# A change to a kernel

A Trainium2 kernel in raw Bass. Each change is traced through the code before it is run; then its result is given, and at the end why.

## The inputs

From the reference program:

~~~python
kernel_name = 'mk_prb_d1_jaxref_r8_7717f1'
~~~

The reference program's inputs, by name, type and shape:

~~~text
L0_attn_hidden_states: float32 [2, 512, 256]
L0_attn_q_w: float32 [256, 2048]
L0_attn_k_w: float32 [256, 2048]
L0_attn_v_w: float32 [256, 2048]
L0_attn_q_conv_w: float32 [2048, 4]
L0_attn_k_conv_w: float32 [2048, 4]
L0_attn_v_conv_w: float32 [2048, 4]
L0_attn_f_w1: float32 [256, 128]
L0_attn_f_w2: float32 [128, 2048]
L0_attn_b_w: float32 [256, 16]
L0_attn_A_log: float32 [16]
L0_attn_dt_bias: float32 [2048]
L0_attn_g_w1: float32 [256, 128]
L0_attn_g_w2: float32 [128, 2048]
L0_attn_g_b2: float32 [2048]
L0_attn_o_norm_w: float32 [128]
L0_attn_o_w: float32 [2048, 256]
L0_ffn_SU_ug: float32 [256]
L0_ffn_SU_dp: float32 [1024]
L0_ffn_Wscale_ug: float32 [2048]
L0_ffn_Wscale_dp: float32 [256]
L0_ffn_W_up: float32 [1024, 256]
L0_ffn_W_gate: float32 [1024, 256]
L0_ffn_W_down: float32 [256, 1024]
~~~

## The kernel

This version passes the check below. Parts that the changes do not touch are left out, as marked.

~~~python
from contextlib import ExitStack
import numpy as np
import concourse.bass as bass
from concourse import mybir
F32 = mybir.dt.float32
U32 = mybir.dt.uint32
ALU = mybir.AluOpType
ACT = mybir.ActivationFunctionType
AX_X = mybir.AxisListType.X
P = 128
BATCH, SEQ, D = 2, 512, 256
HEADS = 16
TOK = BATCH * SEQ
NCH = TOK // P
CPB = SEQ // P
KT = D // P
INTER = 1024
FT = INTER // P
TAPS = 4
LEVELS = 7
LOW = 3
SUB = 1 << LOW
HIGH = LEVELS - LOW
C_MASK = 2 * P
C_SPREAD = C_MASK + 64 * LEVELS
C_BLOCK = C_SPREAD + SUB * P
C_STEP = C_BLOCK + P // SUB
CST_COLS = C_STEP + SUB
EPS_LN, EPS_L2, EPS_NORM = 1e-5, 1e-6, 1e-5
A_Q, A_K, A_F2, A_C = 0, KT * P, 2 * KT * P, 2 * KT * P + P
A_COLS = A_C + 16
B_V, B_G2, B_C = 0, KT * P, KT * P + P
B_COLS = B_C + 16
SUB_STEPS = 4 + 2 * (SUB - 1)
SC_PER_HEAD = LEVELS + 2
PJ_PREP, PJ_LEVEL, PJ_SCAN = 5, 3, 3
def wait(eng, sem, value):
    if isinstance(value, int) and value <= 0:
        return
    eng.wait_ge(sem, value)
def scaled_count(level):
    return 2 + 3 * level
def setup_block(nc, io, sb, ps, names):
    sem = {n: names.enter_context(nc.semaphore("setup_" + n)) for n in (
# ... lines 45 to 48 left out
    acc, xnT, lv, kq = sb["acc"], sb["xnT"], sb["lv"], sb["kq"]
# ... lines 50 to 71 left out
    def xn_tile(c):
        return xn[c // 4][:, (c % 4) * D:(c % 4 + 1) * D]
    with nc.Block() as block:
# ... lines 75 to 84 left out
        def _(pool):
            pool.wait_ge(sem["var"], NCH)
            pool.tensor_tensor(rstd_all, var_eps, sb["powers"][:, 0:NCH], ALU.pow).then_inc(sem["rstd"], 1)
        @block.scalar
        def _(act):
            act.dma_start(ffc[:, 0:288], io["ffn_consts"]).then_inc(sem["ffn_const_loaded"], 16)
            act.dma_start(wd[0][:, :], io["w_down"]).then_inc(sem["down_loaded"], 16)
            for c in range(NCH):
                act.wait_ge(sem["xn_T"], c + 1)
                act.activation(xnT[:, :, c * P:(c + 1) * P],
                               ps[:, 512 * c:512 * c + 2 * P].rearrange("p (k t) -> p k t", k=KT),
                               ACT.Copy).then_inc(sem["xn_T_copied"], 1)
            for n, dst in enumerate((sb["f1T"], sb["g1T"])):
                act.wait_ge(sem["shared"], n + 1)
                act.activation(dst[:, :], ps[:, 1024 * n:1024 * n + 1024], ACT.Copy).then_inc(sem["shared_copied"], 1)
            act.wait_ge(sem["shared"], 3)
            act.activation(beta_tmp, ps[:, 2048:2176], ACT.Exp, scale=-1.0).then_inc(sem["beta_exp"], 1)
            for k in range(KT):
                act.wait_ge(sem["x_had"], k + 1)
                act.activation(x_had[:, k, :], ps[:, 1024 * k:1024 * (k + 1)], ACT.Copy).then_inc(sem["x_had_copied"], 1)
            act.wait_ge(sem["w_scaled"], 1)
            for f in range(FT):
# ... lines 107 to 109 left out
                act.activation(silu_t[f % 2][:, :], ps[:, 2048 * (f % 2):2048 * (f % 2) + 1024], ACT.Silu,
                               scale=wsc16[:, FT + f:FT + f + 1]).then_inc(sem["silu"], 1)
        @block.vector
        def _(dve):
# ... lines 114 to 160 left out
                dve.wait_ge(sem["silu"], f + 1)
# ... lines 162 to 229 left out
def heads_block(nc, io, sb, ps, names):
    def new(*ns):
        for n in ns:
            sem[n] = names.enter_context(nc.semaphore(n))
    sem = {}
    new("a_rows_loaded0", "a_rows_loaded1", "b_rows_loaded0", "b_rows_loaded1", "c_rows_loaded0", "c_rows_loaded1",
        "zeroed", "stored")
    new("q_proj", "k_proj", "v_proj", "gate_proj", "g_proj", "ssq_ready", "ssk_ready", "vT_ready", "oT_ready",
        "out_ready", "scores_ready", "spread_ready", "tt_ready", "x_ready", "r_prod", "p1_ready", "u_ready", "o_ready", "ds_ready")
    new("pj_free", "sc_free")
# ... lines 240 to 248 left out
    block_mask, step_mask = cst[:, C_BLOCK:C_BLOCK + P // SUB], cst[:, C_STEP:C_STEP + SUB]
    xnT, f1T, g1T, acc = sb["xnT"], sb["f1T"], sb["g1T"], sb["acc"]
    k_s, kq, aq, r_t, k_hat, vn, g_sig = (sb[n] for n in ("k", "kq", "aq", "r_t", "k_hat", "vn", "g_sig"))
    q_s, a_s, v_s, o_raw, oT = (sb[n] for n in ("q", "a", "v", "o_raw", "oT"))
    r_c = sb["r_c"][:, :].rearrange("p (c i) -> p c i", c=NCH)
# ... lines 254 to 256 left out
    state, rhs, u_s = sb["state"], sb["rhs"], sb["u"]
    wa, wb, wc = sb["wa"], sb["wb"], sb["wc"]
    tiny = sb["tiny"]
    nk = [tiny[:, 64 * n:64 * n + 8] for n in range(2)]
# ... lines 261 to 269 left out
    def by_chunk(ap):
        return ap.rearrange("p (c i) -> p c i", c=NCH)
# ... lines 272 to 274 left out
    at_low = by_chunk(lv[:, 2 * HIGH * TOK:(2 * HIGH + 1) * TOK])
    raw = [lv[:, (2 * HIGH + 1 + n) * TOK:(2 * HIGH + 2 + n) * TOK] for n in range(2)]
    bc = lv[:, (2 * HIGH + 3) * TOK:(2 * HIGH + 3) * TOK + 512]
    bc_a = bc[:, 0:(SUB - 1) * NCH * (SUB + 1)].rearrange("p (m c i) -> p m c i", m=SUB - 1, c=NCH)
# ... lines 279 to 288 left out
    def halves(ap, l, half):
        return ap.rearrange("p (n two s) -> p n two s", two=2, s=1 << l)[:, :, half, :]
    def chunk_halves(ap, l, half):
        return ap.rearrange("p c (n two s) -> p c n two s", two=2, s=1 << l)[:, :, :, half, :]
    def packed(ap, l):
        return ap.rearrange("p c (n s) -> p c n s", s=1 << l)
    def tot_at(l):
        if l == 0:
            return a_s[:, :]
        at = 1024 - (2048 >> l)
        return tot[:, at:at + (1024 >> l)]
    def each(ap):
        return ap.unsqueeze(2).broadcast_to([P, NCH, P])
# ... lines 302 to 321 left out
    def num(head):
        return 2 * head[0] + head[1]
    with nc.Block() as block:
        @block.sync
        def _(sp):
            def loads(i, b, m, s):
                def known(value):
                    return value if isinstance(value, int) else sp.snap(value)
                def counts(h):
                    return bass.ds(known(h * P), P), known(h - 1), known(h + 1)
                ready_b = counts(num(b)) if b else None
                ready_m = counts(num(m)) if m else None
                if b:
# ... lines 335 to 338 left out
                    wait(sp, sem["z_relu"], used)
                    sp.dma_start(wa[b[1]][:, :], io["rows_a"][at, :]).then_inc(sem[f"a_rows_loaded{b[1]}"], 16)
                if m:
                    at, used, after = ready_m
                    wait(sp, sem["gate_ready"], used)
                    wait(sp, sem["v_silu"], used)
                    sp.dma_start(wb[m[1]][:, :], io["rows_b"][at, :]).then_inc(sem[f"b_rows_loaded{m[1]}"], 16)
                    wait(sp, sem["v_proj"], after)
                    sp.dma_start(wc[m[1]][:, :], io["o_w"][at, :]).then_inc(sem[f"c_rows_loaded{m[1]}"], 16)
# ... lines 348 to 353 left out
        def _(pool):
            for l in range(LOW, LEVELS):
                pool.memset(at_b[l], 0.0).then_inc(sem["zeroed"], 1)
                pool.memset(x_b[l], 0.0).then_inc(sem["zeroed"], 1)
            pool.memset(at_low, 0.0).then_inc(sem["zeroed"], 1)
            def body(i, b, m, s):
                def query_root():
                    pool.wait_ge(sem["ssq_step"], num(b) + 1)
                    wait(pool, sem["rq_ready"], 2 * (num(b) - 1))
                    pool.tensor_tensor(rq[b[1]], ssq_e, inv_root, ALU.pow).then_inc(sem["rq_root"], 1)
                def key_root():
                    pool.wait_ge(sem["ssk_step"], 2 * num(b) + 1)
                    wait(pool, sem["vn_ready"], num(b) - 1)
                    pool.tensor_tensor(nk[b[1]], ssk_e, root, ALU.pow).then_inc(sem["nk_root"], 1)
                def output_root():
                    pool.wait_ge(sem["norm_step"], 4 * num(s) + 3)
                    pool.tensor_tensor(rr, ms, inv_root, ALU.pow).then_inc(sem["norm_root"], 1)
                def first_scales():
                    h, p = num(m), m[1]
                    kk, qq = kq[p][:, 0:TOK], kq[p][:, TOK:2 * TOK]
                    wait(pool, sem["o_ready"], 4 * (h - 1))
                    wait(pool, sem["p1_ready"], 3 * (h - 1))
                    wait(pool, sem["k_silu"], h + 1)
                    wait(pool, sem["q_silu"], h + 1)
                    wait(pool, sem["a_ready"], h + 1)
                    pool.tensor_tensor(kk, k_s[p][:, :], a_s[:, :], ALU.mult).then_inc(sem["scaled"], 1)
                    pool.tensor_tensor(qq, q_s[:, :], a_s[:, :], ALU.mult).then_inc(sem["scaled"], 1)
                def scale(l):
                    h, p = num(m), m[1]
                    before = tot_at(l - 1).rearrange("p (n two) -> p n two", two=2)
                    n = TOK >> l
                    pool.wait_ge(sem["scores_ready"], SC_PER_HEAD * h + l + 1)
                    if l == 1:
                        pool.wait_ge(sem["k_sq"], h + 1)
                    pool.wait_ge(sem["scaled"], 23 * h + scaled_count(l - 1))
                    both = kq[p][:, :].rearrange("p (w n two s) -> p w n two s", w=2, two=2, s=1 << (l - 1))[:, :, :, 1, :]
                    pool.tensor_tensor(both, both, before[:, :, 0].unsqueeze(1).unsqueeze(3)
                                       .broadcast_to([P, 2, n, 1 << (l - 1)]), ALU.mult).then_inc(sem["scaled"], 1)
                    first = halves(k_s[p][:, :], l - 1, 0)
                    pool.tensor_tensor(first, first, before[:, :, 1].unsqueeze(2)
                                       .broadcast_to([P, n, 1 << (l - 1)]), ALU.mult).then_inc(sem["scaled"], 1)
                    if l == LEVELS:
                        wait(pool, sem["s_ready"], 5 * (h - 1))
                    after = totc[p] if l == LEVELS else tot_at(l)
                    pool.tensor_tensor(after, before[:, :, 0], before[:, :, 1], ALU.mult).then_inc(sem["scaled"], 1)
                def spread_blocks():
                    h, p = num(m), m[1]
                    wait(pool, sem["u_ready"], 4 * (h - 1))
                    pool.wait_ge(sem["sub_step"], SUB_STEPS * (h + 1))
                    nb = P // SUB
                    pool.tensor_tensor(r_t[p][:, :].rearrange("p (c n i) -> p c n i", c=NCH, n=nb),
                                       r_c.unsqueeze(2).broadcast_to([P, NCH, nb, SUB]),
                                       block_mask.unsqueeze(1).unsqueeze(3).broadcast_to([P, NCH, nb, SUB]),
                                       ALU.mult).then_inc(sem["r_spread"], 1)
                if m:
                    first_scales()
                    for l in (1, 2, 3, 4):
                        scale(l)
                if b:
                    query_root()
                if m:
                    spread_blocks()
                    scale(5)
                if b:
                    key_root()
                if m:
                    scale(6)
                    scale(7)
                if s:
                    output_root()
            iterations(pool, body)
        @block.tensor
        def _(pe):
            def body(i, b, m, s):
                use = [0]
                hb, hm, hs = (num(x) if x else None for x in (b, m, s))
                def take_pj():
                    wait(pe, sem["pj_free"], pj_before(i, use[0]))
                    use[0] += 1
                def project(w, src, kts, done):
                    take_pj()
                    for n in range(BATCH):
                        for k in range(kts):
                            last = pe.matmul(pj[:, SEQ * n:SEQ * (n + 1)], w[:, P * k:P * (k + 1)],
                                             src[:, k, SEQ * n:SEQ * (n + 1)] if kts > 1
                                             else src[:, SEQ * n:SEQ * (n + 1)],
                                             start=(k == 0), stop=(k == kts - 1))
                    last.then_inc(done, 1)
                def scores(l):
                    p = m[1]
                    if l < 0:
                        pe.wait_ge(sem["k_silu"], hm + 1)
                        pe.wait_ge(sem["q_silu"], hm + 1)
                    else:
                        pe.wait_ge(sem["scaled"], 23 * hm + scaled_count(l))
                    wait(pe, sem["sc_free"], SC_PER_HEAD * hm + l + 1)
                    for c in range(NCH):
                        if l < 0:
                            moving = q_s[:, c * P:(c + 1) * P]
                        else:
                            moving = kq[p][:, :].rearrange("p (w c i) -> p w c i", w=2, c=NCH)[:, :, c, :]\
                                .rearrange("p w (n two s) -> p w n two s", two=2, s=1 << l)[:, :, :, 1, :]
                        last = pe.matmul(sc[:, c * P:(c + 1) * P], k_s[p][:, c * P:(c + 1) * P], moving,
                                         start=True, stop=True)
                    last.then_inc(sem["scores_ready"], 1)
                def spread():
                    pe.wait_ge(sem["atc_ready"], hm + 1)
                    pe.wait_ge(sem["c_ready"], hm + 1)
                    wait(pe, sem["xb_ready"], HIGH * hm)
                    wide = NCH * (SUB + 1)
                    for n in range(SUB):
                        rows = cst[:, C_SPREAD + P * n:C_SPREAD + P * (n + 1)]
                        if n < SUB - 1:
                            pe.matmul(x_p[:, wide * n:wide * (n + 1)], rows, atc, start=True, stop=True)
                        else:
                            last = pe.matmul(x_p[:, wide * n:wide * n + NCH], rows, atc[:, :, SUB],
                                             start=True, stop=True)
                    last.then_inc(sem["spread_ready"], 1)
                def turn_t(l):
                    n = l - LOW
                    if n == 0:
                        pe.wait_ge(sem["r_spread"], hm + 1)
                        pe.wait_ge(sem["bc_ready"], hm + 1)
                        wait(pe, sem["r_updated"], HIGH * hm)
                    else:
                        pe.wait_ge(sem["r_updated"], HIGH * hm + n)
                        pe.wait_ge(sem["xb_ready"], HIGH * hm + n)
                    for c in range(NCH):
                        last = pe.transpose(tt_p[:, c * P:(c + 1) * P], r_t[m[1]][:, c * P:(c + 1) * P], ident)
                    last.then_inc(sem["tt_ready"], 1)
                def x_product(l):
                    n = l - LOW
                    pe.wait_ge(sem["at_ready"], HIGH * hm + n + 1)
                    pe.wait_ge(sem["tc_ready"], HIGH * hm + n + 1)
                    for c in range(NCH):
                        last = pe.matmul(x_p[:, 64 * c:64 * (c + 1)], at_b[l][:, c, :], t_c[:, 64 * c:64 * (c + 1)],
                                         start=True, stop=True)
                    last.then_inc(sem["x_ready"], 1)
                def r_product(l):
                    pe.wait_ge(sem["xb_ready"], HIGH * hm + l - LOW + 1)
                    for c in range(NCH):
                        last = pe.matmul(ru_p[:, 64 * c:64 * (c + 1)], x_b[l][:, c, :],
                                         halves(r_t[m[1]][:, c * P:(c + 1) * P], l, 1), start=True, stop=True)
                    last.then_inc(sem["r_prod"], 1)
                def scan_state(c):
                    p = s[1]
                    pe.wait_ge(sem["s_ready"], 5 * hs + 2 * c - 1)
                    for n in range(BATCH):
                        at = (n * CPB + c) * P
                        last = pe.matmul(seq_a[:, n * P:(n + 1) * P], kq[p][:, at:at + P],
                                         state[c % 2][:, n * P:(n + 1) * P], start=True, stop=True)
                    last.then_inc(sem["p1_ready"], 1)
                def scan_u(c):
                    p = s[1]
                    if c == 0:
                        pe.wait_ge(sem["vn_ready"], hs + 1)
                        pe.wait_ge(sem["r_updated"], HIGH * (hs + 1))
                    else:
                        pe.wait_ge(sem["rhs_ready"], 3 * hs + c)
                    wait(pe, sem["o_copied"], 4 * hs + c)
                    for n in range(BATCH):
                        cc = n * CPB + c
                        rows = vn[p][:, cc * P:(cc + 1) * P] if c == 0 else rhs[:, n * P:(n + 1) * P]
                        last = pe.matmul(seq_b[:, n * P:(n + 1) * P], r_t[p][:, cc * P:(cc + 1) * P], rows,
                                         start=True, stop=True)
                    last.then_inc(sem["u_ready"], 1)
                def scan_out(c):
                    p = s[1]
                    pe.wait_ge(sem["ub_ready"], 4 * hs + c + 1)
                    if c == 0:
                        pe.wait_ge(sem["khat_ready"], hs + 1)
                        pe.wait_ge(sem["aq_ready"], (LEVELS + 1) * (hs + 1))
                    if c < CPB - 1:
                        for n in range(BATCH):
                            cc = n * CPB + c
                            last = pe.matmul(seq_a[:, n * P:(n + 1) * P], k_hat[p][:, cc * P:(cc + 1) * P],
                                             u_s[:, n * P:(n + 1) * P], start=True, stop=True)
                        last.then_inc(sem["ds_ready"], 1)
                    for n in range(BATCH):
                        cc = n * CPB + c
                        last = pe.matmul(seq_b[:, n * P:(n + 1) * P], aq[p][:, cc * P:(cc + 1) * P],
                                         u_s[:, n * P:(n + 1) * P], start=True, stop=(c == 0))
                        if c > 0:
                            last = pe.matmul(seq_b[:, n * P:(n + 1) * P], kq[p][:, TOK + cc * P:TOK + (cc + 1) * P],
                                             state[c % 2][:, n * P:(n + 1) * P], start=False, stop=True)
                    last.then_inc(sem["o_ready"], 1)
                def sums_of_squares(squared, done):
                    take_pj()
                    pe.wait_ge(squared, hb + 1)
                    for c in range(NCH):
                        last = pe.matmul(pj[:, c:c + 1], d[3][:, c * P:(c + 1) * P], sb["ones"][:, 0:1],
                                         start=True, stop=True)
                    last.then_inc(done, 1)
                def turn(src, dst, done):
                    for c in range(NCH):
                        last = pe.transpose(dst[:, c * P:(c + 1) * P], src[:, c * P:(c + 1) * P], ident)
                    last.then_inc(done, 1)
                def turn_v():
                    take_pj()
                    pe.wait_ge(sem["v_silu"], hm + 1)
                    turn(v_s, pj, sem["vT_ready"])
                def turn_o():
                    take_pj()
                    pe.wait_ge(sem["on_ready"], hs + 1)
                    turn(o_raw, pj, sem["oT_ready"])
                def turn_keys():
                    pe.wait_ge(sem["scaled"], 23 * (hm + 1))
                    pe.wait_ge(sem["sc_free"], SC_PER_HEAD * hm + LEVELS + 1)
                    turn(k_s[m[1]], sc, sem["scores_ready"])
                def out_product(half):
                    p = s[1]
                    take_pj()
                    if half == 0:
                        pe.wait_ge(sem["ot_gated"], hs + 1)
                        pe.wait_ge(sem[f"c_rows_loaded{p}"], 16 * (s[0] + 1))
                    for c in range(4):
                        cc = 4 * half + c
                        last = pe.matmul(pj[:, D * c:D * (c + 1)], oT[:, cc * P:(cc + 1) * P], wc[p][:, :],
                                         start=True, stop=True)
                    last.then_inc(sem["out_ready"], 1)
                if m:
                    scores(-1)
                    scores(0)
                if s:
                    scan_u(0)
                if b:
                    pe.wait_ge(sem[f"a_rows_loaded{b[1]}"], 16 * (b[0] + 1))
                    project(wa[b[1]][:, A_Q:], xnT, KT, sem["q_proj"])
                if m:
                    scores(1)
                if s:
                    scan_out(0)
                if b:
                    project(wa[b[1]][:, A_K:], xnT, KT, sem["k_proj"])
                if m:
                    scores(2)
                if s:
                    scan_state(1)
                if m:
                    pe.wait_ge(sem[f"b_rows_loaded{m[1]}"], 16 * (m[0] + 1))
                    project(wb[m[1]][:, B_V:], xnT, KT, sem["v_proj"])
                    spread()
                if s:
                    scan_u(1)
                if m:
                    scores(3)
                    project(wb[m[1]][:, B_G2:], g1T, 1, sem["gate_proj"])
                if s:
                    scan_out(1)
                if b:
                    sums_of_squares(sem["q_sq"], sem["ssq_ready"])
                if m:
                    scores(4)
                if s:
                    scan_state(2)
                if b:
                    sums_of_squares(sem["k_sq"], sem["ssk_ready"])
                if s:
                    scan_u(2)
                if m:
                    scores(5)
                if b:
                    project(wa[b[1]][:, A_F2:], f1T, 1, sem["g_proj"])
                if s:
                    scan_out(2)
                if m:
                    turn_t(3)
                    scores(6)
                if s:
                    scan_state(3)
                if m:
                    x_product(3)
                if s:
                    scan_u(3)
                if m:
                    turn_v()
                    r_product(3)
                if s:
                    scan_out(3)
                if m:
                    turn_t(4)
                    x_product(4)
                    r_product(4)
                    turn_keys()
                    turn_t(5)
                    x_product(5)
                if s:
                    turn_o()
                if m:
                    r_product(5)
                if s:
                    out_product(0)
                if m:
                    turn_t(6)
                    x_product(6)
                if s:
                    out_product(1)
                if m:
                    r_product(6)
            iterations(pe, body)
        @block.scalar
        def _(act):
            def body(i, b, m, s):
                hb, hm, hs = (num(x) if x else None for x in (b, m, s))
                def out_of_pj(name, dst, w, buf, h):
                    act.wait_ge(sem[name + "_proj"], h + 1)
                    act.activation(dst[:, :], pj, ACT.Copy, scale=w).then_inc(sem[name + "_tap0"], 1)
                    act.activation(buf, pj, ACT.Copy).then_inc(sem[name + "_raw"], 1)
                    act.wait_ge(sem[name + "_raw"], h + 1)
                    act.sem_inc(sem["pj_free"], 1)
                def q_out():
                    wait(act, sem["scaled"], 23 * (hb - 1) + 2)
                    wait(act, sem["scores_ready"], SC_PER_HEAD * (hb - 1) + 1)
                    wait(act, sem["q_sq"], hb)
                    wait(act, sem["v_taps"], 3 * (hb - 1))
                    act.wait_ge(sem[f"a_rows_loaded{b[1]}"], 16 * (b[0] + 1))
                    out_of_pj("q", q_s, wa[b[1]][:, A_C + 3:A_C + 4], raw[0], hb)
                def k_out():
                    wait(act, sem["scores_ready"], SC_PER_HEAD * (hb - 1))
                    wait(act, sem["k_taps"], 3 * hb)
                    out_of_pj("k", k_s[b[1]], wa[b[1]][:, A_C + 7:A_C + 8], raw[1], hb)
                def v_out():
                    wait(act, sem["vT_ready"], hm)
                    act.wait_ge(sem[f"b_rows_loaded{m[1]}"], 16 * (m[0] + 1))
                    wait(act, sem["q_taps"], 3 * (hm + 2) if b else 3 * (hm + 1))
                    out_of_pj("v", v_s, wb[m[1]][:, B_C + 3:B_C + 4], raw[0], hm)
                def silu(name, buf, h):
                    act.wait_ge(sem[name + "_taps"], 3 * (h + 1))
                    act.activation(buf[:, :], buf[:, :], ACT.Silu).then_inc(sem[name + "_silu"], 1)
                def square(src, done, silued, free):
                    act.wait_ge(silued, hb + 1)
                    wait(act, *free)
                    act.activation(d[3][:, :], src[:, :], ACT.Square).then_inc(done, 1)
                def gate():
                    act.wait_ge(sem["gate_proj"], hm + 1)
                    act.activation(half_gb, wb[m[1]][:, B_C + 4:B_C + 5], ACT.Copy, scale=0.5)\
                       .then_inc(sem["gate_tanh"], 1)
                    act.wait_ge(sem["gate_tanh"], 2 * hm + 1)
                    wait(act, sem["ot_gated"], hm - 1)
                    act.activation(g_sig[m[1]][:, :], pj, ACT.Tanh, bias=half_gb, scale=0.5)\
                       .then_inc(sem["gate_tanh"], 1)
                    act.wait_ge(sem["gate_tanh"], 2 * hm + 2)
                    act.sem_inc(sem["pj_free"], 1)
                def decay_abs():
                    act.wait_ge(sem["g_proj"], hb + 1)
                    wait(act, sem["z_step"], 3 * hb)
                    act.activation(d[0][:, :], pj, ACT.Abs, bias=wa[b[1]][:, A_C + 8:A_C + 9])\
                       .then_inc(sem["z_abs"], 1)
                def decay_exp():
                    wait(act, sem["a_ready"], hb)
                    act.activation(a_scale, wa[b[1]][:, A_C + 9:A_C + 10], ACT.Exp).then_inc(sem["a_scale"], 1)
                    act.wait_ge(sem["z_abs"], hb + 1)
                    act.activation(d[1][:, :], d[0][:, :], ACT.Exp, scale=-1.0).then_inc(sem["z_exp"], 1)
                def decay_ln():
                    act.wait_ge(sem["z_w"], hb + 1)
                    act.wait_ge(sem["ssk_ready"], hb + 1)
                    act.activation(d[3][:, :], d[0][:, :], ACT.Ln).then_inc(sem["z_ln"], 1)
                def decay_out():
                    act.wait_ge(sem["z_step"], 3 * hb + 3)
                    wait(act, sem["scaled"], 23 * (hb - 1) + scaled_count(1))
                    act.wait_ge(sem["a_scale"], hb + 1)
                    act.activation(a_s[:, :], d[1][:, :], ACT.Exp, scale=a_scale).then_inc(sem["a_ready"], 1)
                def u_out(c):
                    act.wait_ge(sem["u_ready"], 4 * hs + c + 1)
                    wait(act, sem["o_ready"], 4 * hs + c)
                    wait(act, sem["ds_ready"], 3 * hs + min(c, CPB - 1))
                    act.activation(u_s[:, :], seq_b, ACT.Copy).then_inc(sem["ub_ready"], 1)
                def o_out(c):
                    act.wait_ge(sem["o_ready"], 4 * hs + c + 1)
                    if c == 0:
                        wait(act, sem["oT_ready"], hs)
                    act.activation(o_raw[:, :].rearrange("p (b c v) -> p b c v", b=BATCH, c=CPB)[:, :, c, :],
                                   seq_b.rearrange("p (b v) -> p b v", b=BATCH), ACT.Copy)\
                       .then_inc(sem["o_copied"], 1)
                def o_square():
                    act.wait_ge(sem["o_copied"], 4 * hs + 4)
                    wait(act, sem["out_ready"], 2 * hs)
                    act.activation(oT[:, :], o_raw[:, :], ACT.Square).then_inc(sem["o_sq"], 1)
                def spread_out():
                    act.wait_ge(sem["spread_ready"], hm + 1)
                    wait(act, sem["sub_step"], SUB_STEPS * hm)
                    act.activation(bc, x_p, ACT.Copy).then_inc(sem["bc_ready"], 1)
                def t_out(l):
                    act.wait_ge(sem["tt_ready"], HIGH * hm + l - LOW + 1)
                    wait(act, sem["x_ready"], HIGH * hm + l - LOW)
                    act.activation(packed(t_c.rearrange("p (c i) -> p c i", c=NCH), l),
                                   chunk_halves(by_chunk(tt_p), l, 0), ACT.Copy).then_inc(sem["tc_ready"], 1)
                def x_out(l):
                    act.wait_ge(sem["x_ready"], HIGH * hm + l - LOW + 1)
                    if isinstance(hm, int) and hm == 0 and l == LOW:
                        act.wait_ge(sem["zeroed"], 2 * HIGH + 1)
                    wait(act, sem["r_prod"], HIGH * (hm - 1) + l - LOW + 1)
                    act.activation(chunk_halves(x_b[l], l, 0),
                                   packed(x_p.rearrange("p (c i) -> p c i", c=NCH), l), ACT.Copy)\
                       .then_inc(sem["xb_ready"], 1)
                def keys_out():
                    act.wait_ge(sem["scores_ready"], SC_PER_HEAD * (hm + 1))
                    wait(act, sem["ds_ready"], 3 * (hm - 1))
                    act.activation(k_hat[m[1]][:, :], sc, ACT.Copy).then_inc(sem["khat_ready"], 1)
                    act.wait_ge(sem["khat_ready"], hm + 1)
                    act.sem_inc(sem["sc_free"], 1)
                if s:
                    u_out(0)
                if b:
                    q_out()
                if s:
                    o_out(0)
                if b:
                    k_out()
                    silu("q", q_s, hb)
                    square(q_s, sem["q_sq"], sem["q_silu"], (sem["z_step"], 3 * hb))
                if m:
                    v_out()
                    spread_out()
                if s:
                    u_out(1)
                if b:
                    silu("k", k_s[b[1]], hb)
                if m:
                    gate()
                if s:
                    o_out(1)
                if b:
                    square(k_s[b[1]], sem["k_sq"], sem["k_silu"], (sem["ssq_ready"], hb + 1))
                if s:
                    u_out(2)
                if m:
                    silu("v", v_s, hm)
                if b:
                    decay_abs()
                if s:
                    o_out(2)
                if m:
                    t_out(3)
                    x_out(3)
                if s:
                    u_out(3)
                if b:
                    decay_exp()
                if s:
                    o_out(3)
                    o_square()
                if m:
                    t_out(4)
                    x_out(4)
                if b:
                    decay_ln()
                if m:
                    t_out(5)
                    x_out(5)
                    keys_out()
                if b:
                    decay_out()
                if m:
                    t_out(6)
                    x_out(6)
            iterations(act, body)
        @block.vector
        def _(dve):
            def body(i, b, m, s):
                hb, hm, hs = (num(x) if x else None for x in (b, m, s))
                def conv(name, dst, src, w, at, h, ns):
                    for n in ns:
                        if n == 1:
                            dve.wait_ge(sem[name + "_tap0"], h + 1)
                            dve.wait_ge(sem[name + "_raw"], h + 1)
                        else:
                            dve.wait_ge(sem[name + "_taps"], 3 * h + n - 1)
                        y = dst[:, :].rearrange("p (b t) -> p b t", b=BATCH)[:, :, n:]
                        x = src.rearrange("p (b t) -> p b t", b=BATCH)[:, :, 0:SEQ - n]
                        dve.scalar_tensor_tensor(y, x, w[:, at + TAPS - 1 - n:at + TAPS - n], y, ALU.mult, ALU.add)\
                           .then_inc(sem[name + "_taps"], 1)
                def query_factors():
                    p = m[1]
# ... lines 828 to 833 left out
                def diagonal():
# ... lines 835 to 840 left out
                    dve.sem_inc(sem["sc_free"], 1)
                def level_masks(l):
                    p = m[1]
                    mask = masks[l].unsqueeze(1).broadcast_to([P, NCH, 64])
                    keys, queries = by_chunk(sc)[:, :, 0:64], by_chunk(sc)[:, :, 64:128]
                    dve.wait_ge(sem["scores_ready"], SC_PER_HEAD * hm + l + 2)
                    if isinstance(hm, int) and hm == 0 and l == 0:
                        dve.wait_ge(sem["zeroed"], 2 * HIGH + 1)
                    dve.wait_ge(sem["aq_ready"], (LEVELS + 1) * hm + l + 1)
                    if l < LOW:
                        wait(dve, sem["atc_ready"], hm)
                        dve.sem_inc(sem["low_masks_begun"], 1)
                        dve.copy_predicated(chunk_halves(at_low, l, 1), packed(mask.bitcast(U32), l),
                                            packed(keys, l)).then_inc(sem["at_low_ready"], 1)
                    else:
                        wait(dve, sem["x_ready"], HIGH * (hm - 1) + l - LOW + 1)
                        dve.tensor_tensor(chunk_halves(at_b[l], l, 1), packed(keys, l), packed(mask, l), ALU.mult)\
                           .then_inc(sem["at_ready"], 1)
                    dve.copy_predicated(chunk_halves(by_chunk(aq[p][:, :]), l, 1), packed(mask.bitcast(U32), l),
                                        packed(queries, l)).then_inc(sem["aq_ready"], 1)
                    if l < LOW:
                        dve.wait_ge(sem["at_low_ready"], LOW * hm + l + 1)
                    else:
                        dve.wait_ge(sem["at_ready"], HIGH * hm + l - LOW + 1)
                    dve.wait_ge(sem["aq_ready"], (LEVELS + 1) * hm + l + 2)
                    dve.sem_inc(sem["sc_free"], 1)
                def gather_low():
                    dve.wait_ge(sem["at_low_ready"], LOW * (hm + 1))
                    wait(dve, sem["spread_ready"], hm)
                    dve.tensor_reduce(atc[:, :, 0:SUB], at_low.rearrange("p c (n i) -> p c i n", i=SUB), AX_X,
                                      ALU.add).then_inc(sem["atc_ready"], 1)
                def substitute(ns):
                    if ns[0] == 0:
                        dve.wait_ge(sem["bc_ready"], hm + 1)
                        wait(dve, sem["r_spread"], hm)
                        c_low = bc_a[:, :, :, SUB].rearrange("p m c -> p c m")
                        dve.tensor_tensor(scaled_a[:, :, :, 0:SUB - 1], bc_a[:, :, :, 0:SUB - 1],
                                          c_low.unsqueeze(1).broadcast_to([P, SUB - 1, NCH, SUB - 1]), ALU.mult)\
                           .then_inc(sem["sub_step"], 1)
                        dve.tensor_tensor(scaled_a[:, :, :, SUB - 1], bc_a[:, :, :, SUB - 1],
                                          bc_last.rearrange("p c one -> p one c").broadcast_to([P, SUB - 1, NCH]),
                                          ALU.mult).then_inc(sem["sub_step"], 1)
                        dve.tensor_tensor(r_c[:, :, 0:SUB - 1], c_low,
                                          step_mask[:, 0:SUB - 1].unsqueeze(1).broadcast_to([P, NCH, SUB - 1]),
                                          ALU.mult).then_inc(sem["sub_step"], 1)
                        dve.tensor_tensor(r_c[:, :, SUB - 1:SUB], bc_last,
                                          step_mask[:, SUB - 1:SUB].unsqueeze(1).broadcast_to([P, NCH, 1]),
                                          ALU.mult).then_inc(sem["sub_step"], 1)
                    for n in ns:
                        left = SUB - 1 - n
                        dve.wait_ge(sem["sub_step"], SUB_STEPS * hm + 4 + 2 * n)
                        dve.tensor_tensor(sub_tmp[:, :, n + 1:], scaled_a[:, n, :, n + 1:],
                                          r_c[:, :, n:n + 1].broadcast_to([P, NCH, left]), ALU.mult)\
                           .then_inc(sem["sub_step"], 1)
                        dve.wait_ge(sem["sub_step"], SUB_STEPS * hm + 5 + 2 * n)
                        dve.tensor_tensor(r_c[:, :, n + 1:], r_c[:, :, n + 1:], sub_tmp[:, :, n + 1:], ALU.subtract)\
                           .then_inc(sem["sub_step"], 1)
                def update_r(l):
                    dve.wait_ge(sem["r_prod"], HIGH * hm + l - LOW + 1)
                    r = chunk_halves(by_chunk(r_t[m[1]][:, :]), l, 1)
                    dve.tensor_tensor(r, r, packed(ru_p.rearrange("p (c i) -> p c i", c=NCH), l),
                                      ALU.subtract).then_inc(sem["r_updated"], 1)
                def right_side(c):
                    dve.wait_ge(sem["p1_ready"], 3 * hs + c)
                    wait(dve, sem["u_ready"], 4 * hs + c)
                    dve.tensor_tensor(rhs[:, :].rearrange("p (b v) -> p b v", b=BATCH),
                                      vn[s[1]][:, :].rearrange("p (b c v) -> p b c v", b=BATCH, c=CPB)[:, :, c, :],
                                      seq_a.rearrange("p (b v) -> p b v", b=BATCH), ALU.subtract)\
                       .then_inc(sem["rhs_ready"], 1)
                def next_state(c):
                    dve.wait_ge(sem["ds_ready"], 3 * hs + c + 1)
                    wait(dve, sem["o_ready"], 4 * hs + c)
                    nxt = state[(c + 1) % 2]
                    if c == 0:
                        dve.tensor_copy(nxt[:, :], seq_a).then_inc(sem["s_ready"], 1)
                    else:
                        for n in range(BATCH):
                            cc = n * CPB + c
                            dve.scalar_tensor_tensor(nxt[:, n * P:(n + 1) * P], state[c % 2][:, n * P:(n + 1) * P],
                                                     totc[s[1]][:, cc:cc + 1], seq_a[:, n * P:(n + 1) * P],
                                                     ALU.mult, ALU.add).then_inc(sem["s_ready"], 1)
                def query_sums():
                    dve.wait_ge(sem["ssq_ready"], hb + 1)
                    wait(dve, sem["rq_root"], hb)
                    dve.tensor_scalar(ssq_e, pj[:, 0:NCH], EPS_L2, None, ALU.add).then_inc(sem["ssq_step"], 1)
                    dve.wait_ge(sem["ssq_step"], hb + 1)
                    dve.sem_inc(sem["pj_free"], 1)
# ... lines 928 to 938 left out
                def gate():
                    dve.wait_ge(sem["gate_tanh"], 2 * hm + 2)
                    dve.tensor_scalar(g_sig[m[1]][:, :], g_sig[m[1]][:, :], hw[:, 0:1], hw[:, 0:1], ALU.mult,
                                      ALU.add).then_inc(sem["gate_ready"], 1)
                def relu_of_z():
                    dve.wait_ge(sem["z_abs"], hb + 1)
                    dve.tensor_scalar(d[2][:, :], pj, wa[b[1]][:, A_C + 8:A_C + 9], 0.0, ALU.add, ALU.max)\
                       .then_inc(sem["z_relu"], 1)
                    dve.wait_ge(sem["z_relu"], hb + 1)
                    dve.sem_inc(sem["pj_free"], 1)
                def one_plus_x():
                    dve.wait_ge(sem["z_exp"], hb + 1)
                    dve.tensor_scalar(d[0][:, :], d[1][:, :], 1.0, None, ALU.add).then_inc(sem["z_w"], 1)
                    dve.wait_ge(sem["z_w"], hb + 1)
                    dve.scalar_tensor_tensor(d[1][:, :], d[0][:, :], 1.0, d[1][:, :], ALU.subtract, ALU.subtract)\
                       .then_inc(sem["z_step"], 1)
                def minus_softplus():
                    dve.wait_ge(sem["z_ln"], hb + 1)
                    dve.wait_ge(sem["z_step"], 3 * hb + 1)
                    dve.tensor_tensor(d[1][:, :], d[1][:, :], d[3][:, :], ALU.subtract).then_inc(sem["z_step"], 1)
                    dve.wait_ge(sem["z_step"], 3 * hb + 2)
                    dve.tensor_tensor(d[1][:, :], d[1][:, :], d[2][:, :], ALU.subtract).then_inc(sem["z_step"], 1)
                def scaled_v():
                    dve.wait_ge(sem["vT_ready"], hm + 1)
                    dve.wait_ge(sem["nk_root"], hm + 1)
                    wait(dve, sem["rhs_ready"], 3 * (hm - 1))
                    wait(dve, sem["u_ready"], 4 * (hm - 1))
                    dve.tensor_tensor(by_chunk(vn[m[1]][:, :]), by_chunk(pj), each(nk[m[1]]), ALU.mult)\
                       .then_inc(sem["vn_ready"], 1)
                    dve.wait_ge(sem["vn_ready"], hm + 1)
                    dve.sem_inc(sem["pj_free"], 1)
                def norm_sums():
                    dve.wait_ge(sem["o_sq"], hs + 1)
                    dve.tensor_reduce(sso, by_chunk(oT[:, :]), AX_X, ALU.add).then_inc(sem["norm_step"], 1)
                    dve.wait_ge(sem["norm_step"], 4 * hs + 1)
                    dve.wait_ge(sem["rq_ready"], 2 * hs + 2)
                    wait(dve, sem["norm_root"], hs)
                    dve.tensor_tensor(ms, sso, rq2[s[1]], ALU.mult).then_inc(sem["norm_step"], 1)
                    dve.wait_ge(sem["norm_step"], 4 * hs + 2)
                    dve.tensor_scalar(ms, ms, EPS_NORM, None, ALU.add).then_inc(sem["norm_step"], 1)
                def normalize():
                    dve.wait_ge(sem["norm_root"], hs + 1)
                    dve.tensor_tensor(rs, rr, rqd[s[1]], ALU.mult).then_inc(sem["norm_step"], 1)
                    dve.wait_ge(sem["norm_step"], 4 * hs + 4)
                    dve.tensor_tensor(by_chunk(o_raw[:, :]), by_chunk(o_raw[:, :]), each(rs), ALU.mult)\
                       .then_inc(sem["on_ready"], 1)
                def gated():
                    dve.wait_ge(sem["oT_ready"], hs + 1)
                    dve.wait_ge(sem["gate_ready"], hs + 1)
                    dve.tensor_tensor(oT[:, :], pj, g_sig[s[1]][:, :], ALU.mult).then_inc(sem["ot_gated"], 1)
                    dve.wait_ge(sem["ot_gated"], hs + 1)
                    dve.sem_inc(sem["pj_free"], 1)
                def add_out(half):
                    dve.wait_ge(sem["out_ready"], 2 * hs + half + 1)
                    part = acc[:, 4 * half:4 * half + 4, :]
                    dve.tensor_tensor(part, part, pj.rearrange("p (c d) -> p c d", c=4), ALU.add)\
                       .then_inc(sem["acc_added"], 1)
                    dve.wait_ge(sem["acc_added"], 2 * hs + half + 1)
                    dve.sem_inc(sem["pj_free"], 1)
                if m:
                    query_factors()
                    diagonal()
                    level_masks(0)
                if b:
                    conv("q", q_s, raw[0], wa[b[1]], A_C, hb, (1, 2))
                if m:
                    level_masks(1)
                if s:
                    next_state(0)
                if b:
                    conv("q", q_s, raw[0], wa[b[1]], A_C, hb, (3,))
                    conv("k", k_s[b[1]], raw[1], wa[b[1]], A_C + 4, hb, (1,))
                if m:
                    level_masks(2)
                    gather_low()
                if s:
                    right_side(1)
                if b:
                    conv("k", k_s[b[1]], raw[1], wa[b[1]], A_C + 4, hb, (2, 3))
                if m:
                    conv("v", v_s, raw[0], wb[m[1]], B_C, hm, (1,))
                    substitute((0, 1))
                    level_masks(3)
                if s:
                    next_state(1)
                if m:
                    substitute((2, 3, 4, 5, 6))
                    conv("v", v_s, raw[0], wb[m[1]], B_C, hm, (2,))
                if b:
                    query_sums()
                if m:
                    level_masks(4)
                if s:
                    right_side(2)
                if b:
                    key_sums()
                if m:
                    conv("v", v_s, raw[0], wb[m[1]], B_C, hm, (3,))
                    gate()
                    level_masks(5)
                if b:
                    relu_of_z()
                if s:
                    next_state(2)
                if m:
                    level_masks(6)
                if s:
                    right_side(3)
                if m:
                    scaled_v()
                    update_r(3)
                if b:
                    one_plus_x()
                if s:
                    norm_sums()
                if m:
                    update_r(4)
                if s:
                    normalize()
                if b:
                    minus_softplus()
                if s:
                    gated()
                if m:
                    update_r(5)
                if s:
                    add_out(0)
                    add_out(1)
                if m:
                    update_r(6)
            iterations(dve, body)
def build(nc, io):
    with ExitStack() as ctx:
        def buf(name, cols):
            return ctx.enter_context(nc.sbuf_tensor(name, [P, cols], F32))
        def pair(name, cols):
            return [buf(f"{name}{n}", cols) for n in range(2)]
        sb = {
            "xnT": ctx.enter_context(nc.sbuf_tensor("xnT", [P, KT, TOK], F32)),
            "acc": ctx.enter_context(nc.sbuf_tensor("acc", [P, NCH, D], F32)),
            "f1T": buf("f1T", TOK), "g1T": buf("g1T", TOK),
            "lv": buf("level_matrices", 14 * TOK),
            "k": pair("k", TOK), "kq": pair("kq", 2 * TOK), "aq": pair("aq", TOK), "r_t": pair("r_t", TOK),
            "k_hat": pair("k_hat", TOK), "vn": pair("vn", TOK), "g_sig": pair("g_sig", TOK),
            "q": buf("q", TOK), "a": buf("a", TOK), "v": buf("v", TOK),
            "r_c": buf("r_c", NCH * SUB), "sub_tmp": buf("sub_tmp", NCH * SUB), "atc": buf("atc", NCH * (SUB + 1)),
            "o_raw": buf("o_raw", TOK), "oT": buf("oT", TOK),
            "d": [buf(f"d{n}", TOK) for n in range(4)],
            "state": pair("state", BATCH * P), "rhs": buf("rhs", BATCH * P), "u": buf("u", BATCH * P),
            "wa": pair("wa", A_COLS), "wb": pair("wb", B_COLS), "wc": pair("wc", D),
            "cst": buf("cst", CST_COLS), "beta": buf("beta", P), "hw": buf("hw", 1),
            "ones": buf("ones", 2), "tiny": buf("tiny", 178), "powers": buf("powers", 2 * NCH),
        }
        ps = ctx.enter_context(nc.psum_tensor("ps", [P, 4096], F32))
        fills_set = ctx.enter_context(nc.semaphore("fills_set"))
        nc.gpsimd.memset(sb["ones"][:, :], 1.0).then_inc(fills_set, 1)
        nc.gpsimd.memset(sb["powers"][:, 0:NCH], -0.5).then_inc(fills_set, 1)
        nc.gpsimd.memset(sb["powers"][:, NCH:2 * NCH], 0.5).then_inc(fills_set, 1)
        nc.gpsimd.wait_ge(fills_set, 3)
        setup_block(nc, io, sb, ps, ctx)
        heads_block(nc, io, sb, ps, ctx)
def shape_constants():
    h = np.ones((1, 1), np.float32)
    while h.shape[0] < P:
# ... lines 1103 to 1114 left out
def kernel(**inputs):
# ... lines 1116 to 1119 left out
    def k_tiles(w):
        return w.reshape(KT, P, -1).transpose(1, 0, 2)
    def by_head(w):
        return w.reshape(KT, P, HEADS, P).transpose(2, 1, 0, 3).reshape(HEADS, P, KT * P)
    def rank(w):
        return w.reshape(P, HEADS, P).transpose(1, 0, 2)
    def per_channel(w):
        return w.reshape(HEADS, P, -1)
    def fill(n):
        return np.zeros((HEADS, P, n), np.float32)
# ... lines 1130 to 1150 left out
    for name, v in arrays.items():
        v = np.ascontiguousarray(v)
        feed["in_" + name] = v
        io[name] = nc.dram_tensor("in_" + name, v.shape, F32, kind="ExternalInput").ap()
    io["out"] = nc.dram_tensor("out", [TOK, D], F32, kind="ExternalOutput").ap()
# ... lines 1156 to 1159 left out
~~~

## The check

Each version is built for the chip and then run in the instruction-level simulator with its race detector on. The run must end, and the outputs must be finite and agree with the reference within bounds. A version can fail by a data race, a semaphore race, a deadlock, NaN or inf, wrong values, a read of memory that it has not written, or a refusal by the build. The simulator fills memory that was never written with NaN and refuses most reads of bytes that still belong to an earlier tile.

## Change 1, to the kernel above

~~~diff
--- before.py
+++ after.py
@@ -407,17 +407,16 @@
                                        ALU.mult).then_inc(sem["r_spread"], 1)
                 if m:
                     first_scales()
-                    for l in (1, 2, 3, 4):
+                    for l in (1, 2, 3, 4, 5):
                         scale(l)
+                    spread_blocks()
                 if b:
                     query_root()
                 if m:
-                    spread_blocks()
-                    scale(5)
+                    scale(6)
                 if b:
                     key_root()
                 if m:
-                    scale(6)
                     scale(7)
                 if s:
                     output_root()
@@ -573,31 +572,31 @@
                     last.then_inc(sem["out_ready"], 1)
                 if m:
                     scores(-1)
-                    scores(0)
                 if s:
                     scan_u(0)
                 if b:
                     pe.wait_ge(sem[f"a_rows_loaded{b[1]}"], 16 * (b[0] + 1))
                     project(wa[b[1]][:, A_Q:], xnT, KT, sem["q_proj"])
                 if m:
+                    scores(0)
+                if s:
+                    scan_out(0)
+                if b:
+                    project(wa[b[1]][:, A_K:], xnT, KT, sem["k_proj"])
+                if m:
                     scores(1)
-                if s:
-                    scan_out(0)
-                if b:
-                    project(wa[b[1]][:, A_K:], xnT, KT, sem["k_proj"])
-                if m:
-                    scores(2)
                 if s:
                     scan_state(1)
                 if m:
                     pe.wait_ge(sem[f"b_rows_loaded{m[1]}"], 16 * (m[0] + 1))
                     project(wb[m[1]][:, B_V:], xnT, KT, sem["v_proj"])
+                    scores(2)
+                if s:
+                    scan_u(1)
+                if m:
+                    project(wb[m[1]][:, B_G2:], g1T, 1, sem["gate_proj"])
+                    scores(3)
                     spread()
-                if s:
-                    scan_u(1)
-                if m:
-                    scores(3)
-                    project(wb[m[1]][:, B_G2:], g1T, 1, sem["gate_proj"])
                 if s:
                     scan_out(1)
                 if b:
@@ -626,20 +625,20 @@
                 if s:
                     scan_u(3)
                 if m:
+                    r_product(3)
+                if s:
+                    scan_out(3)
+                if m:
+                    turn_t(4)
                     turn_v()
-                    r_product(3)
-                if s:
-                    scan_out(3)
-                if m:
-                    turn_t(4)
                     x_product(4)
+                    turn_keys()
                     r_product(4)
-                    turn_keys()
                     turn_t(5)
+                if s:
+                    turn_o()
+                if m:
                     x_product(5)
-                if s:
-                    turn_o()
-                if m:
                     r_product(5)
                 if s:
                     out_product(0)
@@ -764,13 +763,13 @@
                     square(q_s, sem["q_sq"], sem["q_silu"], (sem["z_step"], 3 * hb))
                 if m:
                     v_out()
+                if s:
+                    u_out(1)
+                if b:
+                    silu("k", k_s[b[1]], hb)
+                if m:
+                    gate()
                     spread_out()
-                if s:
-                    u_out(1)
-                if b:
-                    silu("k", k_s[b[1]], hb)
-                if m:
-                    gate()
                 if s:
                     o_out(1)
                 if b:
@@ -1001,24 +1000,27 @@
                     level_masks(0)
                 if b:
                     conv("q", q_s, raw[0], wa[b[1]], A_C, hb, (1, 2))
+                if s:
+                    next_state(0)
+                if b:
+                    conv("q", q_s, raw[0], wa[b[1]], A_C, hb, (3,))
                 if m:
                     level_masks(1)
-                if s:
-                    next_state(0)
-                if b:
-                    conv("q", q_s, raw[0], wa[b[1]], A_C, hb, (3,))
+                if b:
                     conv("k", k_s[b[1]], raw[1], wa[b[1]], A_C + 4, hb, (1,))
+                if s:
+                    right_side(1)
+                if b:
+                    conv("k", k_s[b[1]], raw[1], wa[b[1]], A_C + 4, hb, (2,))
                 if m:
                     level_masks(2)
                     gather_low()
-                if s:
-                    right_side(1)
-                if b:
-                    conv("k", k_s[b[1]], raw[1], wa[b[1]], A_C + 4, hb, (2, 3))
-                if m:
+                if b:
+                    conv("k", k_s[b[1]], raw[1], wa[b[1]], A_C + 4, hb, (3,))
+                if m:
+                    level_masks(3)
                     conv("v", v_s, raw[0], wb[m[1]], B_C, hm, (1,))
                     substitute((0, 1))
-                    level_masks(3)
                 if s:
                     next_state(1)
                 if m:
~~~

### Trace

1. The hunks, in order.
- Pool: `scale(5)` joins the first loop, `spread_blocks()` moves ahead of `query_root()`, and `scale(6)` ahead of `key_root()`. Semaphores: `scaled`, `r_spread`, `rq_root`, `nk_root`.
- PE, first half: `scores(0)`, `scores(1)` and `scores(2)` each move later, `spread()` moves after `scores(3)`, and `gate_proj` moves before `scores(3)`. PSUM: `sc`, `pj`, `x_p`.
- PE, second half: `turn_v()` moves from before `r_product(3)` to after `turn_t(4)`, `turn_keys()` before `r_product(4)`, and `turn_o()` before `x_product(5)`. PSUM: `pj`, `sc`, `tt_p`, `x_p`, `ru_p`.
- ACT: `spread_out()` moves after `gate()`.
- DVE: `next_state(0)`, `right_side(1)`, `level_masks(1..3)` and the convolution taps are interleaved differently. `scaled_v()` and the `update_r` calls lie outside the hunk.

2. Pool. `scale(l)` waits `scores_ready >= 9h+l+1`, the count that `scores(l-1)` brings; for h=0, `scale(5)` needs 6, from `scores(4)`. `spread_blocks` waits `sub_step >= 18*(h+1)`, which is 4+2*7 increments from `substitute`. Does putting it before `query_root` make a cycle? `query_sums` on DVE comes after all substitutions and waits `rq_root >= hb`, an earlier head's root. `scores(4)` on PE follows the q sums, which need `q_sq` and `pj`, not this head's `rq_root`. No cycle appears here. Part of `query_factors` is left out.

3. PE, first half, with DVE. `scores(0)` now follows `q_proj`. `level_masks(0)` waits `scores_ready >= 9hm+2`, and nothing in `scan_u(0)` or `q_proj` needs that mask. `scores(1)` needs `sc_free >= 9hm+2`, given by `diagonal` and mask 0. `k_proj` needs `pj`, released by `q_out`, which asks for `scores_ready >= 9*(hb-1)+1`; `scores(-1)` is still first. `scores(2)` needs mask 1, which DVE reaches after `conv q 3`. This chain advances.

4. `spread()` waits `atc_ready >= hm+1`, from `gather_low`. That follows `level_masks(2)`, which needs `scores(2)`, issued earlier. `scores(3)` before it needs `sc_free >= 9hm+4`, met by mask 2. On ACT, `silu k` needs `k_taps`, and tap 3 is now after `gather_low`; `gate()` needs `gate_proj`, issued before `scores(3)`. `spread_out` then finds `spread_ready`. `substitute((0, 1))` waits `bc_ready` only after `level_masks(3)` and v tap 1. No wait points backwards.

5. The `pj` sequence q, k, v, gate, ssq, ssk, g, vT, oT, out, out keeps its order, so the ring counts agree as far as printed; `pj_before` is left out.

6. `turn_v()` in the second half. PE after the change issues `x_product(3)`, `scan_u(3)`, `r_product(3)`, `scan_out(3)`, `turn_t(4)`, `turn_v()`. Can `turn_t(4)` start before `turn_v`? For l=4, n=1 and its wait is `pe.wait_ge(sem["r_updated"], HIGH * hm + n)`: for hm=0, 1; for hm=1, 5; for the last head, hm=15, 61. The only producer is `update_r`, one increment per level and four per head. After hm complete heads the count is 4*hm, so the missing increment is `update_r(3)` of this head.

7. Where does DVE issue it? The unchanged lines read `scaled_v()` and then `update_r(3)`. `scaled_v` begins with `dve.wait_ge(sem["vT_ready"], hm + 1)`. `vT_ready` is raised only by `turn(v_s, pj, sem["vT_ready"])` inside `turn_v`, once per head. For hm=0, DVE waits for 1 while the count is 0. PE reaches that increment only past `turn_t(4)`, which waits for `r_updated` 1 while that count is 0.

8. Could another path break the circle? Engine streams are in program order, and a wait blocks what follows it on that engine; the Trainium skill says engines have their own instruction streams and meet only through semaphores. No other printed line increments `r_updated` or `vT_ready`. ACT's `t_out(4)` waits `tt_ready` from `turn_t(4)`, so it stalls as well. In the original order `turn_v()` stood before `r_product(3)`, so DVE passed `scaled_v` first. The calls are under `if m`, so the first middle-stage head meets the cycle, with or without a `b` or `s` head.

9. The remaining moves. `turn_keys` before `r_product(4)` needs `scaled >= 23*(hm+1)` and `sc_free >= 9hm+8`, that is `scale(7)` and mask 6; mask 6 precedes `scaled_v` on DVE, so it adds no cycle. `turn_o` needs `on_ready` from `normalize`, after `update_r(4)`; `r_product(4)` is already issued by then. No new operand shape, buffer or PSUM region appears.

10. Ranking. The certain fault is the cycle PE `turn_t(4)` -> DVE `update_r(3)` behind `scaled_v` -> PE `turn_v` behind `turn_t(4)`. It holds on every schedule at the first middle head. No earlier fault was found on the printed lines. The forecast is a run that stops with PE and DVE waiting on each other.

Verdict before the run: it deadlocks (chance of passing: 2 in 100).

### Result

The version deadlocked.

~~~text
DeadlockException: Deadlock detected!
simulate(): machine quiescent with 7 timeline(s) still parked — deadlock:
  Core 0: PE waits for DVE, DVE waits for PE.
  The program has branches, so an instruction said to be still to come may never run.
  Core 0: PE is stuck at I-1235 (EventSemaphore, just before kernel.py:481): r_updated (Sem197) is 0 and must be >= 1. DVE I-4337 (TensorTensor, kernel.py:900) would add 1, but comes 3 instructions after I-4332, where DVE is stuck; 23 more instructions would add to it.
  Core 0: DVE is stuck at I-4332 (EventSemaphore, just before kernel.py:965): vT_ready (Sem149) is 0 and must be >= 1. PE I-1253 (Matmult, kernel.py:548) would add 1, but comes 17 instructions after I-1235, where PE is stuck; 5 more instructions would add to it.
  Core 0: ACT is stuck at I-3413 (EventSemaphore, just before kernel.py:738): tt_ready (Sem154) is 1 and must be >= 2. PE I-1243 (Matmult, kernel.py:481) would add 1, but comes 8 instructions after I-1235, where PE is stuck; 22 more instructions would add to it.
  Core 0: PL is stuck at I-654 (TensorTensor, kernel.py:379): a_ready (Sem178) is 1 and must be >= 2. ACT I-3432 (Activation, kernel.py:714) would add 1, but comes 13 instructions after I-3413, where ACT is stuck; 4 more instructions would add to it.
  Core 0: SP is stuck at I-492 (DMACopy, kernel.py:347): v_proj (Sem144) is 1 and must be >= 2. PE I-1402 (Matmult, kernel.py:436) would add 1, but comes 146 instructions after I-1235, where PE is stuck; 4 more instructions would add to it.
~~~

## Trying a fix

Steps 6 and 7 found this cycle: PE at `turn_t(4)` sees `r_updated` 0 where 1 is needed; DVE in `scaled_v` sees `vT_ready` 0 where 1 is needed. `update_r(3)` must precede `scaled_v()` on DVE, which keeps the PE move of `turn_v()`.

~~~diff
--- before.py
+++ after.py
@@ -1048,6 +1048,6 @@
                     right_side(3)
                 if m:
+                    update_r(3)
                     scaled_v()
-                    update_r(3)
                 if b:
                     one_plus_x()
~~~

`update_r(3)` waits only on `r_prod`, which `r_product(3)` raises before `turn_t(4)`, so PE can reach `turn_v()` and release `scaled_v()`. The two DVE steps use different buffers, and `vn_ready` and `r_updated` are awaited separately. The `pj` order is unchanged, and `normalize` still has `r_product(4)` before `turn_o()`. The remaining risk is a wait or alias in left-out lines, or a race first reached with all three stages active; a pass is the likelier outcome. Chance of passing: 88 in 100.

The patched version passed the check.

The run confirms that the swap cures the deadlock in the simulator; the patched version was not run on a chip. It adds no wait and keeps every move of change 1. `scaled_v()`, and with it the `pj_free` increment that `turn_o()` needs, now stands behind `update_r(3)`. Moving `turn_v()` back before `turn_t(4)` on PE would be another place, but takes back part of that move. No run tested a hunk alone.

## Why change 1 failed

The deciding rule comes from the code: an increment cannot arrive while its producer stands, on its own engine, behind a wait that the blocked engine must satisfy. In the passing kernel `turn_v()` stood before `r_product(3)` and `turn_t(4)` on PE, which made DVE's order harmless. The Trainium skill's page on debugging hangs names unsatisfiable semaphore waits as a cause of kernel hangs, so a chip would stop too (not run).

The trace in hindsight. The forecast of a deadlock was right, and steps 6, 7 and 8 decided it and hold. Step 5 rested partly on the left-out `pj_before`, step 2 on the partly left-out `query_factors`, and step 3 on the partly left-out `diagonal`. The patched version keeps every move of change 1 and passes, so for the simulator the other reorderings, taken together with the swap on DVE, bring no deadlock or race.

To carry over. When a change moves a producing call later on one engine's stream, find every other engine's wait on its semaphore, and check that no call the producer now follows needs, directly or through further engines, an increment that stands behind that wait.
